# A change to a kernel

A Trainium2 kernel in raw Bass. Each change is traced through the code before it is run; then its result is given, and at the end why.

## The kernel

This version passes the check below. Parts that the changes do not touch are left out, as marked.

~~~python
from contextlib import ExitStack
import concourse.bass as bass
from concourse import mybir
F32 = mybir.dt.float32
BF16 = mybir.dt.bfloat16
I32 = mybir.dt.int32
I16 = mybir.dt.int16
ALU = mybir.AluOpType
ACT = mybir.ActivationFunctionType
X = mybir.AxisListType.X
RMAX = bass.bass_isa.ReduceOp.max
P = 128
D = 128
NT = 32
KEYS = 77
HEADS = 16
# ... lines 17 to 20 left out
BLK = 512
NBLK = NTOK // BLK
TB = BLK // P
MAGIC = 12582912.0
# ... lines 25 to 30 left out
class Sems:
    def __init__(self, nc, ctx, stage):
        self.nc, self.stage, self.made = nc, stage, []
        ctx.callback(self.clear)
    def one(self, name):
        self.made.append(self.nc.alloc_semaphore(f"{self.stage}_{name}"))
        return self.made[-1]
# ... lines 38 to 42 left out
class Chain:
    def __init__(self, eng, sem):
        self.eng, self.sem, self.n = eng, sem, 0
# ... lines 46 to 49 left out
def constants(nc, t, d):
    with ExitStack() as ctx:
# ... lines 52 to 64 left out
        def _(pool):
# ... lines 66 to 88 left out
            step(pool.memset(t["eps_ln"][:], 1e-5))
# ... lines 90 to 94 left out
            step(pool.affine_select(out=t["tri"][:], in_=t["tri"][:], compare_op=ALU.is_ge, fill=0.0, base=-1, pattern=[[1, P]], channel_multiplier=-1))
        @block.scalar
        def _(sc):
            sc.wait_ge(loads, 64)
# ... lines 99 to 111 stand in the diff
        self.shift = ctx.enter_context(nc.sbuf_tensor(stage + "_shift", [P, NT], F32))
    def chunk_of(self, b):
        return next(c for c, at in enumerate(self.at) if at.stop >= (b + 1) * TB)
    def stats(self, v, c):
        at = self.at[c]
        for n in range(at.start, at.stop):
            v.bn_stats(self.st[:, n, :], self.t["x"][:, n * P:(n + 1) * P]).then_inc(self.stat, 1)
        for n in range(at.start, at.stop):
            v.wait_ge(self.stat, n + 1)
            v.bn_aggr(self.mv[:, n, :], self.st[:, n, :]).then_inc(self.var_ready, 1)
    def root(self, sc, c):
        at = self.at[c]
        sc.wait_ge(self.var_ready, at.stop)
        sc.activation(self.rstd[:, at], self.mv[:, at, 1], ACT.Sqrt, bias=self.t["eps_ln"][:]).then_inc(self.rooted, 1)
    def scales(self, v, c):
        at = self.at[c]
        v.wait_ge(self.rooted, c + 1)
        v.reciprocal(self.rstd[:, at], self.rstd[:, at]).then_inc(self.recip, 1)
        v.wait_ge(self.recip, c + 1)
        v.scalar_tensor_tensor(self.shift[:, at], self.mv[:, at, 0], -1.0, self.rstd[:, at], ALU.mult, ALU.mult).then_inc(self.scaled, 1)
    def centre(self, eng, e, b):
# ... lines 133 to 135 left out
        for i in range(TB):
            if self.who[i] == e:
                n = b * TB + i
                xb, rstd, shift = self.t["x"][:, n * P:(n + 1) * P], self.rstd[:, n:n + 1], self.shift[:, n:n + 1]
# ... lines 140 to 144 left out
    def turn(self, pe, b):
        for sem in self.normed.values():
            pe.wait_ge(sem, b + 1)
        if b >= self.banks:
            pe.wait_ge(self.kept, b - self.banks + 1)
        for i in range(TB):
            ins = pe.transpose(self.t["ps"][:, self.bank + b % self.banks, i * P:(i + 1) * P], self.dst(b * TB + i), self.t["ident"][:])
        ins.then_inc(self.turned, 1)
    def keep(self, sc, b):
        sc.wait_ge(self.turned, b + 1)
        sc.activation(self.t["xnT"][:, b * BLK:(b + 1) * BLK], self.t["ps"][:, self.bank + b % self.banks, :], ACT.Copy).then_inc(self.kept, 1)
def two_blocks(a):
    return lambda n: a[n // TB % 2][:, n % TB * P:(n % TB + 1) * P]
def concat_linear(nc, t, d):
    WB = 32
    NW = 9 * P // WB
    with ExitStack() as ctx:
        s = Sems(nc, ctx, "l0x")
        norm = Norm(nc, ctx, t, "l0x", s, two_blocks(t["stage"]), ("pool", "pool", "pool", "act"))
        loads, summed, mean_ready, mixed, mixed_kept, linear, residual = (
# ... lines 165 to 169 left out
        ps, w = t["ps"], t["wstat"]
# ... lines 171 to 224 left out
        def _(pe):
# ... lines 226 to 230 left out
            def linears(b):
# ... lines 232 to 236 left out
                for i in range(TB):
                    n = b * TB + i
                    dst = ps[:, 2 + b % 4, i * P:(i + 1) * P]
# ... lines 240 to 265 left out
def norm_project(nc, t, d, layer, bias_qk=False, row_any=None):
    CH = 8
# ... lines 268 to 273 left out
        turned, kept, q_made, q_kept = s.one("turned"), s.one("kept"), s.one("q_made"), s.one("q_kept")
        ps, w = t["ps"], t["wstat"]
        st = ctx.enter_context(nc.sbuf_tensor(layer + "_np_st", [P, NT, 6], F32))
        mv = ctx.enter_context(nc.sbuf_tensor(layer + "_np_mv", [P, NT, 2], F32))
        rstd = ctx.enter_context(nc.sbuf_tensor(layer + "_np_rstd", [P, NT], F32))
        shift = ctx.enter_context(nc.sbuf_tensor(layer + "_np_shift", [P, NT], F32))
# ... lines 280 to 283 left out
            def stats(c):
                for n in range(c * CH, (c + 1) * CH):
                    v.bn_stats(st[:, n, :], t["x"][:, n * P:(n + 1) * P]).then_inc(stat, 1)
                for n in range(c * CH, (c + 1) * CH):
                    v.wait_ge(stat, n + 1)
                    v.bn_aggr(mv[:, n, :], st[:, n, :]).then_inc(var_ready, 1)
            def scales(c):
                at = slice(c * CH, (c + 1) * CH)
                v.wait_ge(rooted, c + 1)
                v.reciprocal(rstd[:, at], rstd[:, at]).then_inc(recip, 1)
                v.wait_ge(recip, c + 1)
                if row_any is not None:
                    v.tensor_tensor(rstd[:, at], rstd[:, at], row_any[:, at], ALU.mult).then_inc(ranked, 1)
                    v.wait_ge(ranked, c + 1)
                v.scalar_tensor_tensor(shift[:, at], mv[:, at, 0], -1.0, rstd[:, at], ALU.mult, ALU.mult).then_inc(scaled, 1)
# ... lines 299 to 316 left out
            def turn(b):
                pe.wait_ge(normed, b + 1)
                if b >= 2:
                    pe.wait_ge(kept, b - 1)
                for i in range(TB):
                    ins = pe.transpose(ps[:, b % 2, i * P:(i + 1) * P], xn[b % 2][:, i * P:(i + 1) * P], t["ident"][:])
                ins.then_inc(turned, 1)
            def query(b):
                pe.wait_ge(kept, b + 1)
                if b >= 2:
                    pe.wait_ge(q_kept, b - 1)
                pe.matmul(ps[:, 2 + b % 2, :], w[:, 0:128], t["xnT"][:, b * BLK:(b + 1) * BLK], start=True, stop=True).then_inc(q_made, 1)
# ... lines 329 to 337 left out
            def root(c):
                at = slice(c * CH, (c + 1) * CH)
                sc.wait_ge(var_ready, (c + 1) * CH)
                sc.activation(rstd[:, at], mv[:, at, 1], ACT.Sqrt, bias=t["eps_ln"][:]).then_inc(rooted, 1)
            def turn(b):
                sc.wait_ge(turned, b + 1)
                sc.activation(t["xnT"][:, b * BLK:(b + 1) * BLK], ps[:, b % 2, :], ACT.Copy).then_inc(kept, 1)
            def query(b):
                sc.wait_ge(q_made, b + 1)
                sc.activation(t["xnT"][:, b * BLK:(b + 1) * BLK], ps[:, 2 + b % 2, :], fn, **bias(0)).then_inc(q_kept, 1)
# ... lines 348 to 355 left out
def attention(nc, t, d, layer, gate_at, bias_v=False, bias_out=False, masked=False):
    AHEAD = 3
    GK = HG * KEYS
    with ExitStack() as ctx:
# ... lines 360 to 364 left out
        turned, turned_kept, vpad_ready, heads_made, heads_kept, out_made, residual = (
            s.one("turned"), s.one("turned_kept"), s.one("vpad_ready"), s.one("heads_made"), s.one("heads_kept"),
            s.one("out_made"), s.one("residual"))
        ps, w = t["ps"], t["wstat"]
# ... lines 369 to 389 left out
        def _(pool):
# ... lines 391 to 404 left out
            def bias(n):
# ... lines 406 to 423 left out
        def _(pe):
# ... lines 425 to 437 left out
            def turn(n, r):
                if r == 0:
                    pe.wait_ge(normed, n + 1)
                if 4 * n + r >= 2:
                    pe.wait_ge(turned_kept, 4 * n + r - 1)
                for g in range(GROUPS):
                    ins = pe.transpose(ps[0:KEYS, 6 + r % 2, g * P:g * P + P], prob[n % 4][:, HG * g + r, :], t["ident"][:])
                ins.then_inc(turned, 1)
# ... lines 446 to 505 left out
        def _(v):
            def shift(n):
# ... lines 508 to 541 left out
def quantised_ffn(nc, t, d, gate_at, later):
    KB = 352
    NK = NT * KEYS // KB
    C = 3
    W = C * BLK
# ... lines 547 to 549 left out
    with ExitStack() as ctx:
        s = Sems(nc, ctx, "l0f")
        norm = Norm(nc, ctx, t, "l0f", s, two_blocks(t["stage"]), ("pool", "pool", "pool", "act"))
        steps, own_max, all_max, w_turned, w_kept, x_ready, scales = (
# ... lines 554 to 561 stand in the diff
        up, gate = t["l0f_up"], sb("gate", [P, NBLK * W])
        kT, vall, w_later = up[:, 0:NT * KEYS], up[0:KEYS, NT * KEYS:NT * KEYS + NT * P], t["wstat"]
        loads, kl_made, kl_kept, vl_made, vl_kept = s.one("loads"), s.one("kl_made"), s.one("kl_kept"), s.one("vl_made"), s.one("vl_kept")
# ... lines 565 to 570 stand in the diff
            return a[:, j * W:(j + 1) * W]
        def qg(j):
            return at(t["xc"][:].bitcast(I16), j) if j < FIRST else at(qg_more, j - FIRST)
        def qu(j):
            return at(t["xnT"][:].bitcast(I16), j) if j < FIRST else at(qu_more, j - FIRST)
        def whole(j):
            return at(gate[:].bitcast(I32), j)
        def col(k, i):
            return qs[:, 6 * k + i:6 * k + i + 1]
        XS, GATE, H, UP, O = range(5)
        @block.sync
        def _(sp):
            sp.dma_start(w_later[:, 0:512], d[f"{later}_W"]).then_inc(loads, 16)
            sp.dma_start(t["cols"][:, 0:3], d[f"{later}_bqkv"]).then_inc(loads, 16)
        @block.vector
        def _(v):
            step = Chain(v, steps)
            def maximum(k, j, a):
                v.tensor_reduce(maxes[:, k * NBLK + j:k * NBLK + j + 1], a, X, ALU.max, apply_absolute_value=True).then_inc(reduced, 1)
# ... lines 590 to 601 stand in the diff
            def quantise_x(b):
                xb = t["xnT"][:, b * BLK:(b + 1) * BLK]
                step(v.tensor_scalar(xb, xb, col(XS, 3), MAGIC, ALU.mult, ALU.add))
                v.tensor_scalar(xb, xb, MAGIC, col(XS, 2), ALU.subtract, ALU.mult).then_inc(x_ready, 1)
            def gate_max(j):
                v.wait_ge(gate_kept, j + 1)
                maximum(GATE, j, at(gate, j))
            def up_max(j):
                v.wait_ge(up_kept, j + 1)
                maximum(UP, j, at(up, j))
            def quantise_gate(j):
                v.tensor_scalar(qg(j), at(gate, j), col(GATE, 3), None, ALU.mult).then_inc(gate_q, 1)
            def times_sigmoid(j):
                v.wait_ge(sig_whole, j + 1)
                v.scalar_tensor_tensor(at(gate, j), whole(j), 65535.0, qg(j), ALU.min, ALU.mult).then_inc(h_made, 1)
            def h_max(j):
                v.wait_ge(h_made, j + 1)
# ... lines 619 to 676 left out
            step(v.tensor_tensor(col(O, 5), col(O, 4), col(H, 2), ALU.mult))
            step(v.tensor_tensor(col(O, 4), col(H, 2), col(UP, 2), ALU.mult))
# ... lines 679 to 683 left out
            overall(O, 5 * NBLK)
            product_scale(O, 5)
            v.wait_ge(scales, 5)
            raise_o(0)
            step(v.tensor_scalar(col(O, 5), col(O, 2), t["gate"][:, gate_at:gate_at + 1], None, ALU.mult))
            raise_o(1)
            for b in range(NBLK):
# ... lines 691 to 711 stand in the diff
                sc.wait_ge(gate_made, j + 1)
                sc.activation(at(gate, j), ps[:, 3 * (j % 2):3 * (j % 2) + 3, :], ACT.Copy).then_inc(gate_kept, 1)
            def keep_up(j):
                sc.wait_ge(up_made, j + 1)
                sc.activation(at(up, j), ps[:, 3 * (j % 2):3 * (j % 2) + 3, :], ACT.Copy).then_inc(up_kept, 1)
            def sigmoid(j):
                sc.wait_ge(gate_q, j + 1)
                sc.activation(at(gate, j), qg(j), ACT.Sigmoid, scale=col(GATE, 2)).then_inc(sig_made, 1)
            def round_sigmoid(j):
                sc.wait_ge(sig_made, j + 1)
                sc.activation(whole(j), at(gate, j), ACT.Copy, scale=65536.0).then_inc(sig_whole, 1)
            def later_values(b):
                sc.wait_ge(vl_made, b + 1)
                sc.activation(vall[:, b * BLK:(b + 1) * BLK], ps[0:KEYS, 7, :], ACT.Copy).then_inc(vl_kept, 1)
# ... lines 726 to 744 left out
            sc.wait_ge(scales, 3)
            for j in range(NBLK):
                sc.activation(qu(j), at(up, j), ACT.Copy, scale=col(UP, 3)).then_inc(up_q, 1)
            sc.wait_ge(scales, 4)
            for j in range(NBLK - BY_ACT, NBLK):
                sc.activation(qg(j), at(gate, j), ACT.Copy, scale=col(H, 3)).then_inc(h_q_act, 1)
            sc.wait_ge(up_q, NBLK)
            for c in range(NK):
                sc.wait_ge(kl_made, c + 1)
# ... lines 754 to 763 stand in the diff
                for i in range(C):
                    ins = pe.transpose(ps[:, 2 + b, i * P:(i + 1) * P], wraw[:, (b * C + i) * P:(b * C + i + 1) * P], t["ident"][:])
                ins.then_inc(w_turned, 1)
            for b in range(NBLK):
                norm.turn(pe, b)
            pe.wait_ge(w_kept, 3)
            def product(first, j):
# ... lines 771 to 776 stand in the diff
                    pe.wait_ge(gate_kept, j - 1)
                product(C, j).then_inc(gate_made, 1)
            for j in range(NBLK):
                if j < 2:
                    pe.wait_ge(gate_kept, NBLK - 1 + j)
# ... lines 782 to 788 stand in the diff
                        pe.wait_ge(kl_kept, b)
                    pe.matmul(ps[:, 6, 0:KB], w_later[:, 128:256], t["ctxT"][:, b * KB:(b + 1) * KB], start=True, stop=True).then_inc(kl_made, 1)
                if b >= 1:
                    pe.wait_ge(vl_kept, b)
                for i in range(TB):
# ... lines 794 to 800 stand in the diff
                for i in range(TB):
                    for c in range(C):
                        at_i = b * W + c * BLK + i * P
# ... lines 804 to 809 stand in the diff
        rows = t["own_rows"]
        ln = Norm(nc, ctx, t, stage + "r", s, lambda n: rows[:, n, 0:D], ("pool", "pool", "pool", "dve" if norm else "act"), ring=False)
# ... lines 812 to 815 left out
        ps, w = t["ps"], t["wstat"]
# ... lines 817 to 820 left out
        raw = ctx.enter_context(nc.sbuf_tensor(stage + "_route_raw", [P, NT, E], F32))
# ... lines 822 to 902 left out
        def _(v):
            step = Chain(v, steps)
            def take(b):
# ... lines 906 to 909 left out
                dst = raw if norm else t["scores"]
# ... lines 911 to 951 left out
def top_two(nc, t, E, gate_at):
    with ExitStack() as ctx:
        s = Sems(nc, ctx, "top2")
        steps, rank_ready, shifted, exp_ready = s.one("steps"), s.one("rank_ready"), s.one("shifted"), s.one("exp_ready")
        def sb(name, shape):
            return ctx.enter_context(nc.sbuf_tensor("top2_" + name, shape, F32))
        rank, work, best = (sb(n, [P, NT, E]) for n in ("rank", "work", "best"))
        one, two = t["hots"]
        v1, v2, first, p1, p2 = (sb(n, [P, NT]) for n in ("v1", "v2", "first", "p1", "p2"))
# ... lines 961 to 995 left out
    CH = NT
    NHI = G
# ... lines 998 to 1013 left out
        consts, table_ready, hi_hot_ready, hi_token_ready, hi_tile_ready, lo_ready, listed = (
            s.one("consts"), s.one("table_ready"), s.one("hi_hot_ready"), s.one("hi_token_ready"), s.one("hi_tile_ready"), s.one("lo_ready"),
            s.one("listed"))
        loads, gate_made, up_made, gelu_ready, up_kept, h_ready, down_made, out_kept, added, x_stored, rows_stored = (
            s.one("loads"), s.one("gate_made"), s.one("up_made"), s.one("gelu_ready"), s.one("up_kept"), s.one("h_ready"), s.one("down_made"),
            s.one("out_kept"), s.one("added"), s.one("x_stored"), s.one("rows_stored"))
# ... lines 1020 to 1023 left out
        def sb(name, shape, dt=F32):
            return ctx.enter_context(nc.sbuf_tensor("topk_" + name, shape, dt))
# ... lines 1026 to 1031 left out
        high, low, found, reached, nextf, ordinal = sb("high", [P, 1]), sb("low", [P, 1]), sb("found", [P, 1]), sb("reached", [P, 3]), sb("nextf", [P, 3]), sb("ordinal", [P, 3])
# ... lines 1033 to 1037 left out
        enough, fewer, sel, hi = sb("enough", [P, E]), sb("fewer", [P, E, NT]), sb("sel", [P, E, NT]), sb("hi", [P, E, NT])
        lo_16 = sb("lo_16", [P, E * NT], BF16)
        iota_lo, iota_hi, tile, token = sb("iota_lo", [P, P]), sb("iota_hi", [P, NHI]), sb("tile", [P, CH], BF16), sb("token", [P, 1])
        lo_table, lo_hot = sb("lo_table", [P, P, CH], BF16), sbs("lo_hot", [P, P, CH], 2, BF16)
        hi_hot, hi_num = sb("hi_hot", [P, E * NT, NHI], BF16), sb("hi_num", [P, E * NT, 2, NHI], BF16)
# ... lines 1043 to 1052 left out
        ps, ident = u["ps"], u["ident"]
# ... lines 1054 to 1063 left out
        cols = lambda b: slice(b * BLK, (b + 1) * BLK)
# ... lines 1065 to 1430 left out
def slot_lists(nc, u, stage, E, NG, two_choices):
    G = u["G"]
    GS = G * P
    RW = D if two_choices else D + E
    NHI = NG * G if two_choices else G
    CH = NT
    NC = 2 if two_choices else E
    with ExitStack() as ctx:
        s = Sems(nc, ctx, stage + "slots")
        steps, sums, iotas, lo_ready, hi_ready, hot_used, listed, hot_step, taken = (
            s.one("steps"), s.one("sums"), s.one("iotas"), s.two("lo_ready"), s.one("hi_ready"), s.two("hot_used"),
            s.two("listed"), s.two("hot_step"), s.two("taken"))
        table_ready = s.one("table_ready")
        rows_ready, stored = s.one("rows_ready"), s.one("stored")
        def sb(name, shape, dt=F32):
            return ctx.enter_context(nc.sbuf_tensor(f"{stage}_slots_{name}", shape, dt))
        rows, zero = u["own_rows"], sb("zero", [P, RW])
        rank = sb("rank", [P, E, NT])
        lo, hi, tile = sb("lo", [P, NC * CH]), sb("hi", [P, NC * CH]), sb("tile", [P, CH])
        iota_lo, iota_hi, iota_e, iota_g = sb("iota_lo", [P, P]), sb("iota_hi", [P, NHI]), sb("iota_e", [P, E]), sb("iota_g", [P, NG])
# ... lines 1451 to 1458 stand in the diff
            groups, first, ones_e = sb("groups", [P, E]), sb("first", [P, E]), sb("ones_e", [P, E])
            begun = sb("begun", [P, NG, E + 1])
            picked = sb("picked", [P, NT, E])
            eid = sb("eid", [P, NG])
        ps = u["ps"]
# ... lines 1464 to 1480 left out
        def _(sp):
            by_tile = lambda a: a.rearrange("(n p) f -> p n f", p=P)
            sp.wait_ge(iotas, 1)
            if not two_choices:
                sp.dma_start(by_tile(u["sum_rows"]), zero[:, 0:D].unsqueeze(1).broadcast_to([P, NT + TB, D])).then_inc(stored, 16)
                sp.wait_ge(rows_ready, 1)
            sp.dma_start(by_tile(u["rows"][NTOK:NTOK + BLK, :]), zero[:].unsqueeze(1).broadcast_to([P, TB, RW])).then_inc(stored, 16)
# ... lines 1488 to 1490 left out
        def _(sc):
            sc.wait_ge(iotas, 2)
            sc.activation(lo_table[:], iota_lo[:].unsqueeze(2).broadcast_to([P, P, CH]), ACT.Copy).then_inc(table_ready, 1)
            def take(j, p):
# ... lines 1495 to 1502 stand in the diff
            pe.matmul(ps[:, 1, 0:W], u["tri"][:], flat(sel), start=True, stop=True).then_inc(sums, 1)
            pe.matmul(ps[:, 2, 0:W], u["ones"][:], flat(sel), start=True, stop=True).then_inc(sums, 1)
            def product(p):
# ... lines 1506 to 1512 stand in the diff
            product(1)
        @block.vector
        def _(v):
# ... lines 1516 to 1518 left out
            if two_choices:
                v.wait_ge(iotas, 8)
                step(v.tensor_scalar(groups[:], rank[:, :, NT - 1], 1.0 / GS, (GS - 1.0) / GS - 0.5 + 0.5 / GS, ALU.mult, ALU.add))
                step(v.tensor_scalar(groups[:], groups[:], MAGIC, MAGIC, ALU.add, ALU.subtract))
# ... lines 1523 to 1535 stand in the diff
                step(v.scalar_tensor_tensor(rank[:], first[:].unsqueeze(2).broadcast_to([P, E, NT]), float(GS), rank[:], ALU.mult, ALU.add))
                for c, hot in enumerate(u["hots"]):
                    step(v.tensor_tensor(picked[:], hot[:], rank[:].rearrange("p e n -> p n e"), ALU.mult))
# ... lines 1539 to 1559 stand in the diff
            step(v.scalar_tensor_tensor(slot[:], slot[:], -1.0, none[:], ALU.add, ALU.add))
            step(v.tensor_copy(u["slots"][:, 0:NG * G], slot[:]))
            v.memset(u["slots"][:, NG * G:], 0)
def chosen_experts(nc, u, d, stage, E, NG, C):
    G = u["G"]
# ... lines 1565 to 1570 left out
    with ExitStack() as ctx:
        s = Sems(nc, ctx, stage)
        up_came, down_came, x_came, y_stored = ([s.one(f"{n}{p}") for p in range(W)] for n in ("up_came", "down_came", "x_came", "y_stored"))
        x_turned, x_kept, made, acted, down_made, y_ready, load_step, table_in = (
            s.one("x_turned"), s.one("x_kept"), s.one("made"), s.one("acted"), s.one("down_made"), s.one("y_ready"),
            s.one("load_step"), s.one("table_in"))
        ps = u["ps"]
        def sbs(name, shape, n):
            return [ctx.enter_context(nc.sbuf_tensor(f"{stage}_g_{name}{p}", shape, F32)) for p in range(n)]
        wu, wd, xg, y = sbs("wu", [P, n_up], W), sbs("wd", [P, width - n_up], W), sbs("xg", [P, G, D], W), sbs("y", [P, G, D], W)
        xgT, h = sbs("xgT", [P, GS], 2), sbs("h", [P, C, GS], 2)
        zero, for_load, warm = (sbs(n, [P, 1], 1)[0] for n in ("zero", "for_load", "warm"))
# ... lines 1583 to 1627 left out
        def _(pe):
            def turn(g):
                pe.wait_ge(x_came[g % W], 16 * G * (g // W + 1))
                if g >= 2:
                    pe.wait_ge(x_kept, g - 1)
                for i in range(G):
                    ins = pe.transpose(ps[:, 6 + g % 2, i * P:(i + 1) * P], xg[g % W][:, i, :], u["ident"][:])
                ins.then_inc(x_turned, 1)
# ... lines 1636 to 1642 left out
            def down(g):
                pe.wait_ge(acted, C * (g + 1))
                pe.wait_ge(down_came[g % W], 16 * (g // W + 1))
                if g >= 2:
                    pe.wait_ge(y_ready, g - 1)
                for i in range(G):
                    for c in range(C):
                        ins = pe.matmul(ps[:, 4 + g % 2, i * P:(i + 1) * P], h[g % 2][:, c, i * P:(i + 1) * P], wd[g % W][:, c * P:(c + 1) * P],
                                        start=(c == 0), stop=(c == C - 1))
                ins.then_inc(down_made, 1)
# ... lines 1653 to 1661 left out
        def _(sc):
            def keep(g):
                sc.wait_ge(x_turned, g + 1)
                if g >= 2:
                    sc.wait_ge(made, C * (g - 1))
                sc.activation(xgT[g % 2][:], ps[:, 6 + g % 2, 0:GS], ACT.Copy).then_inc(x_kept, 1)
# ... lines 1668 to 1702 left out
def combine_project(nc, t, d, layer, later):
    KB = 352
    NK = NT * KEYS // KB
    R = 8
    with ExitStack() as ctx:
        s = Sems(nc, ctx, layer + "c")
        loads, halved, added, stat, var_ready, rooted, recip, scaled, normed, turned, kept = (
            s.one("loads"), s.one("halved"), s.one("added"), s.one("stat"), s.one("var_ready"), s.one("rooted"), s.one("recip"),
            s.one("scaled"), s.one("normed"), s.one("turned"), s.one("kept"))
        q_made, q_squared, q_summed, q_rooted, q_inverted, q_normed, q_turned, q_kept = (
# ... lines 1713 to 1717 left out
        w_later, kl_made, kl_kept, vl_made, vl_kept = s.one("w_later"), s.one("kl_made"), s.one("kl_kept"), s.one("vl_made"), s.one("vl_kept")
        came = [s.one(f"came{r}") for r in range(R)]
        load_step = s.one("load_step")
        ps, w = t["ps"], t["wstat"]
# ... lines 1722 to 1724 left out
        st, mv, rstd, shift = sbs("st", [P, NT, 6], 1)[0], sbs("mv", [P, NT, 2], 1)[0], sbs("rstd", [P, NT], 1)[0], sbs("shift", [P, NT], 1)[0]
# ... lines 1726 to 1731 left out
        at = lambda b: slice(b * TB, (b + 1) * TB)
        cols = lambda n: slice(n * P, (n + 1) * P)
# ... lines 1734 to 1772 left out
            def turn(b):
                pe.wait_ge(normed, b + 1)
                if b >= 2:
                    pe.wait_ge(kept, b - 1)
                for i in range(TB):
                    ins = pe.transpose(ps[:, b % 2, i * P:(i + 1) * P], xn[b % 2][:, i * P:(i + 1) * P], t["ident"][:])
                ins.then_inc(turned, 1)
            def query(b):
                pe.wait_ge(kept, b + 1)
                if b >= 2:
                    pe.wait_ge(q_normed, b - 1)
                for i, n in enumerate(tiles(b)):
                    ins = pe.matmul(ps[:, 2 + b % 2, i * P:(i + 1) * P], t["xnT"][:, cols(n)], w[:, 0:128], start=True, stop=True)
                ins.then_inc(q_made, 1)
# ... lines 1787 to 1837 left out
            def root(b):
                sc.wait_ge(var_ready, TB * (b + 1))
                sc.activation(rstd[:, at(b)], mv[:, at(b), 1], ACT.Sqrt, bias=t["eps_ln"][:]).then_inc(rooted, 1)
            def centre(b):
                sc.wait_ge(scaled, b + 1)
                if b >= 2:
                    sc.wait_ge(turned, b - 1)
                for i, n in enumerate(tiles(b)):
                    ins = sc.activation(xn[b % 2][:, i * P:(i + 1) * P], t["x"][:, cols(n)], ACT.Identity, scale=rstd[:, n:n + 1], bias=shift[:, n:n + 1])
                ins.then_inc(normed, 1)
            def keep(b):
                sc.wait_ge(turned, b + 1)
                sc.activation(t["xnT"][:, b * BLK:(b + 1) * BLK], ps[:, b % 2, :], ACT.Copy).then_inc(kept, 1)
# ... lines 1851 to 1900 left out
            def stats(b):
                for n in tiles(b):
                    v.wait_ge(added, n + 1)
                    v.bn_stats(st[:, n, :], t["x"][:, cols(n)]).then_inc(stat, 1)
                for n in tiles(b):
                    v.wait_ge(stat, n + 1)
                    v.bn_aggr(mv[:, n, :], st[:, n, :]).then_inc(var_ready, 1)
            def scales(b):
                v.wait_ge(rooted, b + 1)
                v.reciprocal(rstd[:, at(b)], rstd[:, at(b)]).then_inc(recip, 1)
                v.wait_ge(recip, b + 1)
                v.scalar_tensor_tensor(shift[:, at(b)], mv[:, at(b), 0], -1.0, rstd[:, at(b)], ALU.mult, ALU.mult).then_inc(scaled, 1)
# ... lines 1913 to 1945 left out
    UP = 5
    with ExitStack() as ctx:
        s = Sems(nc, ctx, stage)
        norm = Norm(nc, ctx, t, stage, s, two_blocks(t["stage"]), ("pool", "pool", "pool", "pool"), bank=5, banks=1)
# ... lines 1950 to 1953 left out
        down_made, residual, gb_ready, biased = s.one("down_made"), s.one("residual"), s.one("gb_ready"), s.one("biased")
        ps = t["ps"]
# ... lines 1956 to 2124 left out
def build(nc, d, out, stages=range(8)):
    with ExitStack() as ctx:
        t = {}
        def sb(name, shape, dt=F32):
            t[name] = ctx.enter_context(nc.sbuf_tensor(f"sb_{name}", shape, dt))
# ... lines 2130 to 2133 left out
        sb("xnT", [P, NTOK])
# ... lines 2135 to 2137 left out
        sb("ident", [P, P])
        sb("identb", [P, P], BF16)
        sb("ones", [P, P])
        sb("eps_ln", [P, 1])
# ... lines 2142 to 2156 left out
        sb("cols", [P, 16])
# ... lines 2158 to 2161 left out
        t["ps"] = ctx.enter_context(nc.psum_tensor("ps", [P, 8, 512], F32))
        def keys_and_values(own, layer):
            return (own.enter_context(nc.sbuf_tensor(layer + "_kT", [P, NT * KEYS], F32)),
                    own.enter_context(nc.sbuf_tensor(layer + "_vall", [KEYS, NT * P], F32)))
# ... lines 2166 to 2171 left out
        def token_choice():
            with ExitStack() as own:
                u = dict(t)
                E = 16
                def sb(name, shape, dt=F32):
                    return own.enter_context(nc.sbuf_tensor(f"l3f_route_{name}", shape, dt))
# ... lines 2178 to 2182 left out
        def routed(stage, E, NG, G, select, norm, experts, two_choices=False):
            with ExitStack() as own:
                u = dict(t)
                u["G"] = G
                def sb(name, shape, dt=F32):
                    return own.enter_context(nc.sbuf_tensor(f"{stage}_route_{name}", shape, dt))
# ... lines 2189 to 2195 left out
                    u["expert_of"] = sb("expert_of", [P, NG], I32)
# ... lines 2197 to 2201 left out
                slot_lists(nc, u, stage, E, NG, two_choices)
                experts(u)
        constants(nc, t, d)
        with ExitStack() as own:
# ... lines 2206 to 2208 left out
            with ExitStack() as weights:
                for name in ("l0f_wraw", "l0f_wT"):
                    u[name] = weights.enter_context(nc.sbuf_tensor(f"sb_{name}", [P, 9 * P], F32))
                if 0 in stages:
                    concat_linear(nc, u, d)
# ... lines 2214 to 2220 stand in the diff
            if 3 in stages:
                PAIR = 2
# ... lines 2223 to 2226 left out
            t["w_later"] = held.enter_context(nc.sbuf_tensor("l3x_w", [P, 512], F32))
# ... lines 2228 to 2231 left out
            if 6 in stages:
                u = dict(t)
                u["kT"], u["vall"], u["wstat"] = t["kT_later"], t["vall_later"], t["w_later"]
# ... lines 2235 to 2238 left out
def laid_out(i):
# ... lines 2240 to 2257 left out
        E, F, _ = w.shape
        return w.reshape(E, F // P, P, D).transpose(0, 2, 1, 3).reshape(E, P, F // P * D)
    def column(b):
        E, F = b.shape
        return b.reshape(E, F // P, P).transpose(0, 2, 1)
    up, gate, down = a["L0_ffn_w_up"], a["L0_ffn_w_gate"], a["L0_ffn_w_down"]
# ... lines 2264 to 2271 left out
    turn = lambda w: w.transpose(0, 2, 1)
# ... lines 2273 to 2285 left out
~~~

## The check

Each version is built for the chip and then run in the instruction-level simulator with its race detector on. The run must end, and the outputs must be finite and agree with the reference within bounds. A version can fail by a data race, a semaphore race, a deadlock, NaN or inf, wrong values, a read of memory that it has not written, or a refusal by the build. The simulator fills memory that was never written with NaN and refuses most reads of bytes that still belong to an earlier tile. The race detector takes semaphore waits and drains, with what follows from them, as order. Queue order serves between TensorE's matmuls and transposes, except in the row-tile case below; on another engine it does not order a compute instruction's write after an earlier compute instruction's read, whatever the distance. It also counts as data races, when nothing orders them, two engines on one PSUM bank and 32-partition quadrant, reads included; two matmuls from different row tiles of one tiling mode into one bank and quadrant; and two Pool instructions in which different Q7 cores both read or both write the same 16 partitions, the cores being counted from each operand's start partition. A wait on an engine's compute instruction covers its earlier compute instructions. Most reads of SBUF or PSUM bytes last written under another tensor's name are refused, padding included.

## Change 1, to the kernel above

~~~diff
--- before.py
+++ after.py
@@ -99,13 +99,16 @@
             sc.activation(t["gate"][:], t["graw"][:], ACT.Tanh).then_inc(gates, 1)
 class Norm:
     CHUNKS = (4, 4, 8, 8, 8)
-    def __init__(self, nc, ctx, t, stage, s, dst, who, bank=0, ring=True, banks=2):
+    def __init__(self, nc, ctx, t, stage, s, dst, who, bank=0, ring=True, banks=2, chunks=CHUNKS, like=None):
         self.t, self.dst, self.who, self.bank, self.ring, self.banks = t, dst, who, bank, ring, banks
-        self.at = [slice(sum(self.CHUNKS[:c]), sum(self.CHUNKS[:c + 1])) for c in range(len(self.CHUNKS))]
+        self.at = [slice(sum(chunks[:c]), sum(chunks[:c + 1])) for c in range(len(chunks))]
         self.stat, self.var_ready, self.rooted, self.recip, self.scaled = (
             s.one("stat"), s.one("var_ready"), s.one("rooted"), s.one("recip"), s.one("scaled"))
         self.normed = {e: s.one(f"normed_{e}") for e in sorted(set(who))}
         self.turned, self.kept = s.one("turned"), s.one("kept")
+        if like is not None:
+            self.st, self.mv, self.rstd, self.shift = like.st, like.mv, like.rstd, like.shift
+            return
         self.st = ctx.enter_context(nc.sbuf_tensor(stage + "_st", [P, NT, 6], F32))
         self.mv = ctx.enter_context(nc.sbuf_tensor(stage + "_mv", [P, NT, 2], F32))
         self.rstd = ctx.enter_context(nc.sbuf_tensor(stage + "_rstd", [P, NT], F32))
@@ -554,8 +557,10 @@
             s.one(n) for n in ("steps", "own_max", "all_max", "w_turned", "w_kept", "x_ready", "scales"))
         gate_made, gate_kept, up_made, up_kept, gate_q, sig_made, sig_whole = (
             s.one(n) for n in ("gate_made", "gate_kept", "up_made", "up_kept", "gate_q", "sig_made", "sig_whole"))
-        h_made, h_q, h_q_act, up_q, o_made, warm, o_raised, o_ready, down_made, residual, magic_ready, reduced = (
-            s.one(n) for n in ("h_made", "h_q", "h_q_act", "up_q", "o_made", "warm", "o_raised", "o_ready", "down_made", "residual", "magic_ready", "reduced"))
+        h_made, h_q, h_q_act, up_q, o_made, found, o_raised, o_ready, down_made, residual, magic_ready, reduced = (
+            s.one(n) for n in ("h_made", "h_q", "h_q_act", "up_q", "o_made", "found", "o_raised", "o_ready", "down_made", "residual", "magic_ready", "reduced"))
+        after = Norm(nc, ctx, t, "l0f_after", Sems(nc, ctx, "l0f_after"), two_blocks(t["stage"]), ("pool", "pool", "pool", "act"), bank=4, chunks=(TB,) * NBLK, like=norm)
+        q_made, q_kept = s.one("q_made"), s.one("q_kept")
         ps, wraw, wT = t["ps"], t["l0f_wraw"], t["l0f_wT"]
         def sb(name, shape, dt=F32):
             return ctx.enter_context(nc.sbuf_tensor("l0f_" + name, shape, dt))
@@ -565,6 +570,7 @@
         FIRST = 2 * NTOK // W
         qg_more, qu_more = (sb(f"{n}_more", [P, (NBLK - FIRST) * W], I16) for n in ("qg", "qu"))
         maxes, qs, magic = sb("maxes", [P, 5 * NBLK]), sb("qs", [P, 32]), sb("magic", [P, 1])
+        root_first, root_warm = sb("root_first", [P, 1]), s.one("root_warm")
         block = ctx.enter_context(nc.Block())
         NCH = len(Norm.CHUNKS)
         def at(a, j):
@@ -590,12 +596,16 @@
             def overall(k, so_far):
                 v.wait_ge(reduced, so_far)
                 v.tensor_reduce(col(k, 0), maxes[:, k * NBLK:(k + 1) * NBLK], X, ALU.max).then_inc(own_max, 1)
+            def highest(k, n):
+                v.wait_ge(all_max, n)
+                v.tensor_reduce(col(k, 1), ps[:, 6, 0:P], X, ALU.max).then_inc(found, 1)
+                v.wait_ge(found, n)
             def own_scale(k, n):
-                v.wait_ge(all_max, n)
+                highest(k, n)
                 step(v.tensor_scalar(col(k, 2), col(k, 1), 1.0 / QMAX, 1e-12, ALU.mult, ALU.max))
                 v.reciprocal(col(k, 3), col(k, 2)).then_inc(scales, 1)
             def product_scale(k, n):
-                v.wait_ge(all_max, n)
+                highest(k, n)
                 step(v.tensor_scalar(col(k, 2), col(k, 1), col(k, 5), 1e-12, ALU.mult, ALU.max))
                 step(v.reciprocal(col(k, 3), col(k, 2)))
                 v.tensor_tensor(col(k, 3), col(k, 3), col(k, 4), ALU.mult).then_inc(scales, 1)
@@ -691,21 +701,16 @@
                 if b + 2 < NBLK:
                     raise_o(b + 2)
                 add(b)
+                v.wait_ge(residual, b + 1)
+                after.stats(v, b)
+                after.scales(v, b)
         @block.gpsimd
         def _(pool):
-            def everywhere(k, n):
-                pool.wait_ge(own_max, n)
-                pool.partition_all_reduce(col(k, 1), col(k, 0), P, RMAX).then_inc(all_max, 1)
             pool.memset(magic[:], -MAGIC).then_inc(magic_ready, 1)
-            pool.wait_ge(magic_ready, 1)
-            pool.partition_all_reduce(qs[:, 31:32], magic[:], P, RMAX).then_inc(warm, 1)
             for b in range(NBLK):
                 norm.centre(pool, "pool", b)
-            everywhere(XS, 1)
-            everywhere(GATE, 2)
-            everywhere(UP, 3)
-            everywhere(H, 4)
-            everywhere(O, 5)
+            for b in range(NBLK):
+                after.centre(pool, "pool", b)
         @block.scalar
         def _(sc):
             def keep_gate(j):
@@ -754,10 +759,27 @@
                 sc.activation(kT[:, c * KB:(c + 1) * KB], ps[:, 6, 0:KB], ACT.Identity, bias=t["cols"][:, 1:2]).then_inc(kl_kept, 1)
                 later_values(c)
             later_values(NBLK - 1)
-            sc.wait_ge(magic_ready, 1)
-            for b in range(NBLK):
+            def lower_o(b):
                 sc.wait_ge(o_raised, b + 1)
                 sc.activation(at(gate, b), at(gate, b), ACT.Identity, bias=magic[:]).then_inc(o_ready, 1)
+            def query(b):
+                sc.wait_ge(q_made, b + 1)
+                sc.activation(t["xnT"][:, b * BLK:(b + 1) * BLK], ps[:, 6 + b % 2, :], ACT.Identity, bias=t["cols"][:, 0:1]).then_inc(q_kept, 1)
+            sc.wait_ge(magic_ready, 1)
+            sc.activation(root_first[:], t["eps_ln"][:], ACT.Sqrt).then_inc(root_warm, 1)
+            lower_o(0)
+            lower_o(1)
+            for b in range(NBLK + 3):
+                if b + 2 < NBLK:
+                    lower_o(b + 2)
+                if b < NBLK:
+                    after.root(sc, b)
+                if 1 <= b <= NBLK:
+                    after.centre(sc, "act", b - 1)
+                if 2 <= b <= NBLK + 1:
+                    after.keep(sc, b - 2)
+                if b >= 3:
+                    query(b - 3)
         @block.tensor
         def _(pe):
             for b in range(3):
@@ -771,6 +793,12 @@
                 for c in range(C):
                     ins = pe.matmul(ps[:, 3 * (j % 2) + c, :], wT[:, (first + c) * P:(first + c + 1) * P], t["xnT"][:, j * BLK:(j + 1) * BLK], start=True, stop=True)
                 return ins
+            def everywhere(k, n):
+                pe.wait_ge(own_max, n)
+                if n >= 2:
+                    pe.wait_ge(found, n - 1)
+                pe.matmul(ps[:, 6, 0:P], col(k, 0).broadcast_to([P, P]), t["ident"][:], start=True, stop=True).then_inc(all_max, 1)
+            everywhere(XS, 1)
             for j in range(NBLK):
                 pe.wait_ge(x_ready, j + 1)
                 if j >= 2:
@@ -782,7 +810,12 @@
                 else:
                     pe.wait_ge(up_kept, j - 1)
                 product(0, j).then_inc(up_made, 1)
+                if j == 0:
+                    everywhere(GATE, 2)
+            everywhere(UP, 3)
+            everywhere(H, 4)
             pe.wait_ge(loads, 32)
+            pe.wait_ge(found, 4)
             for b in range(NBLK):
                 if b < NK:
                     if b >= 1:
@@ -794,7 +827,9 @@
                     n = b * TB + i
                     ins = pe.matmul(ps[0:KEYS, 7, i * P:(i + 1) * P], t["ctxT"][:, n * KEYS:(n + 1) * KEYS], w_later[:, 256:384], start=True, stop=True)
                 ins.then_inc(vl_made, 1)
-            for b in range(NBLK):
+            pe.wait_ge(kl_kept, NK)
+            everywhere(O, 5)
+            def down(b):
                 pe.wait_ge(o_ready, b + 1)
                 if b >= 4:
                     pe.wait_ge(residual, b - 3)
@@ -804,6 +839,26 @@
                         ins = pe.matmul(ps[:, b % 4, i * P:(i + 1) * P], gate[:, at_i:at_i + P], wT[:, (2 * C + c) * P:(2 * C + c + 1) * P],
                                         start=(c == 0), stop=(c == C - 1))
                 ins.then_inc(down_made, 1)
+            def query(b):
+                pe.wait_ge(after.kept, b + 1)
+                if b == 0:
+                    pe.wait_ge(found, 5)
+                elif b == 1:
+                    pe.wait_ge(vl_kept, NBLK)
+                else:
+                    pe.wait_ge(q_kept, b - 1)
+                pe.matmul(ps[:, 6 + b % 2, :], w_later[:, 0:128], t["xnT"][:, b * BLK:(b + 1) * BLK], start=True, stop=True).then_inc(q_made, 1)
+            for b in range(NBLK):
+                down(b)
+                if b >= 2:
+                    after.turn(pe, b - 2)
+                if b >= 3:
+                    query(b - 3)
+            after.turn(pe, NBLK - 2)
+            query(NBLK - 3)
+            after.turn(pe, NBLK - 1)
+            query(NBLK - 2)
+            query(NBLK - 1)
 def route_scores(nc, t, d, stage, E, norm):
     with ExitStack() as ctx:
         s = Sems(nc, ctx, stage + "r")
@@ -1451,8 +1506,9 @@
         token, spare_row = sb("token", [P, 1]), sb("spare_row", [P, NG * G])
         lo_hot = [sb(f"lo_hot{p}", [P, P, CH], BF16) for p in range(2)]
         lo_table, lo_16 = sb("lo_table", [P, P, CH], BF16), sb("lo_16", [P, NC * CH], BF16)
-        hi_hot, hi_num = [sb(f"hi_hot{p}", [P, NHI, CH], BF16) for p in range(2)], [sb(f"hi_num{p}", [P, 2, NHI, CH], BF16) for p in range(2)]
-        hi_table, hi_16, tile_16 = sb("hi_table", [P, NHI, CH], BF16), sb("hi_16", [P, NC * CH], BF16), sb("tile_16", [P, CH], BF16)
+        hi_hot, hi_num = [sb(f"hi_hot{p}", [P, CH, NHI], BF16) for p in range(2)], [sb(f"hi_num{p}", [P, CH, 2, NHI], BF16) for p in range(2)]
+        hi_table, tile_table = sb("hi_table", [P, CH, NHI], BF16), sb("tile_table", [P, CH, NHI], BF16)
+        hi_wide, hi_spread, hi_found = [sb(f"hi_wide{p}", [P, CH, NHI], BF16) for p in range(2)], s.one("hi_spread"), s.one("hi_found")
         nums = sb("nums", [P, NG * G, 2])
         slot, none = sb("slot", [P, NG * G]), sb("none", [P, NG * G])
         if two_choices:
@@ -1495,8 +1551,11 @@
                 sc.wait_ge(listed[p], j + 1)
                 sc.activation(nums[:].rearrange("p h k -> p k h"), ps[:, 4, 0:2 * NHI].rearrange("p (k h) -> p k h", k=2), ACT.Copy).then_inc(taken[p], 1)
             sc.wait_ge(iotas, 6)
-            sc.activation(hi_table[:], iota_hi[:].unsqueeze(2).broadcast_to([P, NHI, CH]), ACT.Copy).then_inc(table_ready, 1)
-            sc.activation(tile_16[:], tile[:], ACT.Copy).then_inc(table_ready, 1)
+            sc.activation(hi_table[:], iota_hi[:].unsqueeze(1).broadcast_to([P, CH, NHI]), ACT.Copy).then_inc(table_ready, 1)
+            sc.activation(tile_table[:], tile[:].unsqueeze(2).broadcast_to([P, CH, NHI]), ACT.Copy).then_inc(table_ready, 1)
+            for p in range(2):
+                sc.wait_ge(hi_found, 1)
+                sc.activation(hi_wide[p][:], hi[:, p * CH:(p + 1) * CH].unsqueeze(2).broadcast_to([P, CH, NHI]), ACT.Copy).then_inc(hi_spread, 1)
             take(0, 1)
         @block.tensor
         def _(pe):
@@ -1506,7 +1565,7 @@
                 pe.wait_ge(lo_ready[p], 1)
                 pe.wait_ge(hi_ready, 2 * p + 2)
                 for i in range(CH):
-                    ins = pe.matmul(ps[:, 4, 0:2 * NHI], lo_hot[p][:, :, i], hi_num[p][:, :, :, i].rearrange("p k h -> p (k h)"),
+                    ins = pe.matmul(ps[:, 4, 0:2 * NHI], lo_hot[p][:, :, i], hi_num[p][:, i, :, :].rearrange("p k h -> p (k h)"),
                                     start=(p == 0 and i == 0), stop=(p == 1 and i == CH - 1))
                 ins.then_inc(listed[p], 1)
             product(0)
@@ -1523,13 +1582,6 @@
                 step(v.memset(ones_e[:], 1.0))
                 step(v.tensor_tensor_scan(first[:], ones_e[:], groups[:], 0.0, ALU.mult, ALU.add))
                 step(v.tensor_tensor(first[:], first[:], groups[:], ALU.subtract))
-                step(v.memset(begun[:], 0.0))
-                step(v.tensor_tensor(begun[:, :, 0:E], iota_g[:].unsqueeze(2).broadcast_to([P, NG, E]),
-                                     first[:].unsqueeze(1).broadcast_to([P, NG, E]), ALU.is_ge))
-                step(v.tensor_tensor(u["of_expert"][:], begun[:, :, 0:E], begun[:, :, 1:E + 1], ALU.subtract))
-                step(v.tensor_tensor(begun[:, :, 0:E], u["of_expert"][:], iota_e[:].unsqueeze(1).broadcast_to([P, NG, E]), ALU.mult))
-                step(v.tensor_reduce(eid[:], begun[:, :, 0:E], X, ALU.add))
-                step(v.tensor_copy(u["expert_of"][:], eid[:]))
             step(v.tensor_tensor(flat(rank), flat(rank), ps[:, 2, 0:W], ALU.subtract))
             step(v.tensor_tensor(flat(rank), flat(rank), ps[:, 1, 0:W], ALU.add))
             if two_choices:
@@ -1539,21 +1591,29 @@
                     step(v.tensor_reduce(lo[:, c * NT:(c + 1) * NT], picked[:], X, ALU.add))
                 v.tensor_copy(u["dest"][:], lo[:])
             step(v.tensor_scalar(hi[:], lo[:], 1.0 / P, -0.5 + 0.5 / P, ALU.mult, ALU.add))
-            step(v.tensor_scalar(hi[:], hi[:], MAGIC, MAGIC, ALU.add, ALU.subtract))
-            step(v.tensor_copy(hi_16[:], hi[:]))
+            v.tensor_scalar(hi[:], hi[:], MAGIC, MAGIC, ALU.add, ALU.subtract).then_inc(hi_found, 1)
+            v.wait_ge(hi_found, 1)
             step(v.scalar_tensor_tensor(lo_16[:], hi[:], -float(P), lo[:], ALU.mult, ALU.add))
             v.wait_ge(table_ready, 3)
             def low(p):
                 v.tensor_tensor(lo_hot[p][:], lo_table[:], lo_16[:, p * CH:(p + 1) * CH].unsqueeze(1).broadcast_to([P, P, CH]),
                                 ALU.is_equal).then_inc(lo_ready[p], 1)
             def high(p):
-                step(v.tensor_tensor(hi_hot[p][:], hi_table[:], hi_16[:, p * CH:(p + 1) * CH].unsqueeze(1).broadcast_to([P, NHI, CH]), ALU.is_equal))
-                v.tensor_scalar(hi_num[p][:, 0, :, :], hi_hot[p][:], token[:], None, ALU.mult).then_inc(hi_ready, 1)
-                v.tensor_tensor(hi_num[p][:, 1, :, :], hi_hot[p][:], tile_16[:].unsqueeze(1).broadcast_to([P, NHI, CH]), ALU.mult).then_inc(hi_ready, 1)
+                v.wait_ge(hi_spread, p + 1)
+                step(v.tensor_tensor(hi_hot[p][:], hi_table[:], hi_wide[p][:], ALU.is_equal))
+                v.tensor_scalar(hi_num[p][:, :, 0, :], hi_hot[p][:], token[:], None, ALU.mult).then_inc(hi_ready, 1)
+                v.tensor_tensor(hi_num[p][:, :, 1, :], hi_hot[p][:], tile_table[:], ALU.mult).then_inc(hi_ready, 1)
             low(0)
             high(0)
             low(1)
             high(1)
+            step(v.memset(begun[:], 0.0))
+            step(v.tensor_tensor(begun[:, :, 0:E], iota_g[:].unsqueeze(2).broadcast_to([P, NG, E]),
+                                 first[:].unsqueeze(1).broadcast_to([P, NG, E]), ALU.is_ge))
+            step(v.tensor_tensor(u["of_expert"][:], begun[:, :, 0:E], begun[:, :, 1:E + 1], ALU.subtract))
+            step(v.tensor_tensor(begun[:, :, 0:E], u["of_expert"][:], iota_e[:].unsqueeze(1).broadcast_to([P, NG, E]), ALU.mult))
+            step(v.tensor_reduce(eid[:], begun[:, :, 0:E], X, ALU.add))
+            step(v.tensor_copy(u["expert_of"][:], eid[:]))
             v.wait_ge(taken[1], 1)
             step(v.scalar_tensor_tensor(slot[:], nums[:, :, 1], float(P), nums[:, :, 0], ALU.mult, ALU.add))
             step(v.scalar_tensor_tensor(none[:], slot[:], 0.0, spare_row[:], ALU.is_equal, ALU.mult))
@@ -2214,7 +2274,6 @@
                 if 1 in stages:
                     quantised_ffn(nc, u, d, 4, "l1x")
             if 2 in stages:
-                norm_project(nc, u, d, "l1x", bias_qk=True)
                 attention(nc, u, d, "l1x", 1, bias_v=True, bias_out=True)
         with ExitStack() as held:
             t["maskall"] = held.enter_context(nc.sbuf_tensor("l3x_maskall", [P, NT * KEYS], BF16))
~~~

### Trace

1. Hunks in order.
 - `Norm`: new `chunks` and `like`. With `like`, it keeps its own semaphores and shares `st`, `mv`, `rstd`, `shift`.
 - Ffn setup: `warm` becomes `found`; a second norm `after` (bank 4, two banks, eight chunks of 4); `q_made`, `q_kept`; `root_first` [P,1]; `root_warm`.
 - Ffn vector: `highest` reduces `ps[:, 6, 0:P]`; `after.stats` and `after.scales` follow each `add(b)`.
 - Ffn Pool: the all-reduces go; `after.centre` is added.
 - Ffn scalar: a pipelined tail of `lower_o`, root, centre, keep, query.
 - Ffn tensor: `everywhere` as a matmul into bank 6; `down`, `after.turn` (banks 4, 5), `query` (banks 6, 7).
 - `slot_lists`: the hi tables become [P, CH, NHI]; `hi_wide`, `tile_table`, `hi_spread`, `hi_found` are new; the `begun` chain moves later.
 - `build`: `norm_project` for l1x is removed.

2. `Norm` chunks. `(TB,) * NBLK` is eight fours, so `at[c]` is 4c..4c+4 and `chunk_of(b)` gives b (b=0: stop 4; b=3: 16; b=7: 32). `after` has fresh semaphores: `stat` and `var_ready` reach 4, 16, 32 at chunks 0, 3, 7, matching `n + 1` and `at.stop`. `rooted`, `recip`, `scaled` reach c+1.

3. Are the shared statistics overwritten while the first norm still reads them? The first write is `bn_stats` after `v.wait_ge(residual, 1)`, which follows the first block's add, whose input is `down(0)`. PE issues `down(0)` after every `norm.turn`, and those wait for both `normed` semaphores, so Pool and ScalarE have finished reading `rstd` and `shift`. The same chain covers `t["stage"]` for `after.centre` on blocks 0 and 1. Closed.

4. Cross-partition maximum. `pe.matmul(ps[:, 6, 0:P], col(k, 0).broadcast_to([P, P]), t["ident"][:], ...)` gives out[i,j] = sum over p of col[p]·ident[p,j] = col[j]. Each row holds all 128 maxima, and the X reduction leaves the overall maximum in each partition. Both operands are fp32 in SBUF, the output is 512 bytes in one bank, and the vector input is a single PSUM tensor. All other terms are finite times zero. The stationary operand has step 0 along the free dimension and its partitions come from dim 0. Legal and right.

5. Bank 6. The XS matmul follows the norm turns (banks 0, 1) and the weight turns (2 to 4); products use 0 to 5. Call n waits `found` n-1, and `found` n comes after VectorE's read. The key projection starts after `pe.wait_ge(found, 4)`. NK = 32·77/352 = 7, and `pe.wait_ge(kl_kept, NK)` asks for 7, which the printed `for c in range(NK)` supplies, before the O matmul. `query(0)` waits `found` 5. Bank 7's last value product is read by ScalarE before `vl_kept` 8, which `query(1)` awaits; `query(2)` waits `q_kept` 1. No two engines meet in banks 6 or 7.

6. Does PE block on a maximum that needs later PE work? `everywhere(GATE, 2)` stands after `product(0, 0)` and needs `own_max` 2. All eight gate products are already issued, and `gate_kept` depends only on them. UP stands after all up products. H needs sigmoid work, not PE. Before the change, ScalarE already waited for `scales` 4 before taking keys, so PE waiting for `found` 4 first adds no cycle. VectorE's exact call order is in left-out lines; nothing printed makes `overall(GATE, ...)` follow `up_max(1)`.

7. Deadlock in the tail, by hand. Before its loop VectorE does `raise_o(0)` and `raise_o(1)`, and ScalarE lowers both.
 - b=0: VectorE raises 2, ScalarE lowers 2. PE `down(0)` has `o_ready` 1; add and stats bring `var_ready` 4; ScalarE `root(0)`; VectorE `scales(0)`.
 - b=1: raise and lower 3; `down(1)`; `root(1)`; ScalarE centres block 0.
 - b=2: `down(2)` has `o_ready` 3 from the first trip; `root(2)`; centre 1; keep 0 waits `turned` 1, which PE issues after `down(2)` with `normed_act` 1 present.
 - b=3: PE `down(3)`, `turn(1)` with `normed_act` 2 from ScalarE trip 2, `query(0)` with `kept` 1. ScalarE then does root 3, centre 2, keep 1, query 0.
 - b=4: `down(4)` needs `residual` 1. `turn(2)` needs `kept` 1 and centre 2; `query(1)` needs `kept` 2 from trip 3. Centre 3 needs `turned` 2 at most.
 - End: ScalarE trip 8 does centre 7, keep 6, query 5. PE `turn(6)` needs `normed_act` 7 (trip 7), `query(5)` needs `kept` 6 (trip 7) and `q_kept` 4 (trip 6), `turn(7)` needs centre 7 (trip 8). Trip 9: keep 7, query 6; trip 10: query 7. PE's `query(7)` needs `kept` 8 and `q_kept` 6 (trip 9). It drains.

8. PSUM in the tail. Downs use banks 0 to 3 and VectorE reads them; `down(4)` reuses bank 0 after `residual` 1. Turns use 4 and 5, last holding up product 7. That was read by ScalarE's `keep_up`, earlier on the engine whose `o_ready` PE awaits. `turn(2)` waits `kept` 1. Disjoint and ordered.

9. `xnT` holds `qu(0..4)` as int16. `after.keep(0)` overwrites it. Is `qu` still needed? The O maximum is found before `raise_o(0)`, so all eight O products exist by `own_max` 5, and `lower_o` and `down` use only `gate`. The body of `raise_o` is left out; its name and `at(gate, b)` in `lower_o` point to work on `gate`. No printed line reads `qu` there. The in-place query write waits `q_made` b+1, after PE read the block.

10. Removing `norm_project`. The query is now `w_later[:, 0:128]` times `xnT`, with bias `cols[:, 0:1]`. Both came in on `loads` 32, which PE awaited before `kl_made`, so ScalarE is covered through it. `w_later` is `t["wstat"]`, the same tensor the removed stage used. Statistics read `x` after `residual` b+1, and centres follow `scaled`.

11. Pool and warm-up. Pool fills `magic`, and ScalarE waits `magic_ready` before using it. `root_first` is written and never read; `eps_ln` comes from the constants stage.

12. `slot_lists`. The moved `begun` lines sit outside `if two_choices`, where `begun` is defined. Is the other mode built? `lo` is written in the printed code only under `two_choices`, and the unconditional `hi` line reads it, so the passing kernel could not run the other mode. Not a fault here.

13. Hi path. VectorE increments `hi_found` at the rounded `hi`. ScalarE waits 1, writes `hi_wide[0]` and `hi_wide[1]`, and `high(p)` waits `hi_spread` p+1. `table_ready` still totals 3. `hi_num[:, i, :, :]` is 2·NHI contiguous values in the same k, h order, so bank 4 has the same layout. `hi_ready` is 2 then 4. ScalarE reaches `take` only after both spreads, which do not need PE's `product` calls: no cycle. `first`, `iota_g`, `iota_e` are not rewritten before the moved chain, and `step` orders it internally. Growth is three bf16 tables of 64·NHI bytes less small ones; the stage total cannot be formed.

14. Weighing. No fault was met in the printed lines. The riskiest new access is the reuse of bank 6 for the maxima, closed by `pe.wait_ge(found, n - 1)` with `pe.wait_ge(kl_kept, NK)`. The `xnT` overwrite and the routing stage's space rest partly on left-out lines. The forecast is a pass.

Verdict before the run: it passes the check (chance of passing: 82 in 100).

### Result

The version passed the check.

## Why change 1 passed

A near version deadlocked:

~~~text
DeadlockException: Deadlock detected!
simulate(): machine quiescent with 59 timeline(s) still parked — deadlock:
  core 0 I-1092: parked on SemWait { wait: SyncWait { sync_type: semaphore, id: 139, ant_name: Some("l0f_after_scaled"), wait_mode: sem_ge_imm, wait_value: Some(1), wait_reg: None }, receive_overhead_ns: 35 }
  core 0 I-1196: parked on SemWait { wait: SyncWait { sync_type: semaphore, id: 116, ant_name: Some("l0f_gate_made"), wait_mode: sem_ge_imm, wait_value: Some(1), wait_reg: None }, receive_overhead_ns: 8 }
[cut]
~~~

From that version to this one (the hunks that bear on the fault; 6 others are left out):

~~~diff
--- before.py
+++ after.py
@@ -558,6 +558,6 @@
         gate_made, gate_kept, up_made, up_kept, gate_q, sig_made, sig_whole = (
             s.one(n) for n in ("gate_made", "gate_kept", "up_made", "up_kept", "gate_q", "sig_made", "sig_whole"))
-        h_made, h_q, h_q_act, up_q, o_made, warm, o_raised, o_ready, down_made, residual, magic_ready, reduced = (
-            s.one(n) for n in ("h_made", "h_q", "h_q_act", "up_q", "o_made", "warm", "o_raised", "o_ready", "down_made", "residual", "magic_ready", "reduced"))
+        h_made, h_q, h_q_act, up_q, o_made, found, o_raised, o_ready, down_made, residual, magic_ready, reduced = (
+            s.one(n) for n in ("h_made", "h_q", "h_q_act", "up_q", "o_made", "found", "o_raised", "o_ready", "down_made", "residual", "magic_ready", "reduced"))
         after = Norm(nc, ctx, t, "l0f_after", Sems(nc, ctx, "l0f_after"), two_blocks(t["stage"]), ("pool", "pool", "pool", "act"), bank=4, chunks=(TB,) * NBLK, like=norm)
         q_made, q_kept = s.one("q_made"), s.one("q_kept")
@@ -597,10 +597,14 @@
                 v.wait_ge(reduced, so_far)
                 v.tensor_reduce(col(k, 0), maxes[:, k * NBLK:(k + 1) * NBLK], X, ALU.max).then_inc(own_max, 1)
+            def highest(k, n):
+                v.wait_ge(all_max, n)
+                v.tensor_reduce(col(k, 1), ps[:, 6, 0:P], X, ALU.max).then_inc(found, 1)
+                v.wait_ge(found, n)
             def own_scale(k, n):
-                v.wait_ge(all_max, n)
+                highest(k, n)
                 step(v.tensor_scalar(col(k, 2), col(k, 1), 1.0 / QMAX, 1e-12, ALU.mult, ALU.max))
                 v.reciprocal(col(k, 3), col(k, 2)).then_inc(scales, 1)
             def product_scale(k, n):
-                v.wait_ge(all_max, n)
+                highest(k, n)
                 step(v.tensor_scalar(col(k, 2), col(k, 1), col(k, 5), 1e-12, ALU.mult, ALU.max))
                 step(v.reciprocal(col(k, 3), col(k, 2)))
@@ -703,19 +707,9 @@
         @block.gpsimd
         def _(pool):
-            def everywhere(k, n):
-                pool.wait_ge(own_max, n)
-                pool.partition_all_reduce(col(k, 1), col(k, 0), P, RMAX).then_inc(all_max, 1)
             pool.memset(magic[:], -MAGIC).then_inc(magic_ready, 1)
-            pool.wait_ge(magic_ready, 1)
-            pool.partition_all_reduce(qs[:, 31:32], magic[:], P, RMAX).then_inc(warm, 1)
             for b in range(NBLK):
                 norm.centre(pool, "pool", b)
             for b in range(NBLK):
                 after.centre(pool, "pool", b)
-            everywhere(XS, 1)
-            everywhere(GATE, 2)
-            everywhere(UP, 3)
-            everywhere(H, 4)
-            everywhere(O, 5)
         @block.scalar
         def _(sc):
@@ -800,4 +794,10 @@
                     ins = pe.matmul(ps[:, 3 * (j % 2) + c, :], wT[:, (first + c) * P:(first + c + 1) * P], t["xnT"][:, j * BLK:(j + 1) * BLK], start=True, stop=True)
                 return ins
+            def everywhere(k, n):
+                pe.wait_ge(own_max, n)
+                if n >= 2:
+                    pe.wait_ge(found, n - 1)
+                pe.matmul(ps[:, 6, 0:P], col(k, 0).broadcast_to([P, P]), t["ident"][:], start=True, stop=True).then_inc(all_max, 1)
+            everywhere(XS, 1)
             for j in range(NBLK):
                 pe.wait_ge(x_ready, j + 1)
@@ -811,5 +811,10 @@
                     pe.wait_ge(up_kept, j - 1)
                 product(0, j).then_inc(up_made, 1)
+                if j == 0:
+                    everywhere(GATE, 2)
+            everywhere(UP, 3)
+            everywhere(H, 4)
             pe.wait_ge(loads, 32)
+            pe.wait_ge(found, 4)
             for b in range(NBLK):
                 if b < NK:
@@ -823,4 +828,6 @@
                     ins = pe.matmul(ps[0:KEYS, 7, i * P:(i + 1) * P], t["ctxT"][:, n * KEYS:(n + 1) * KEYS], w_later[:, 256:384], start=True, stop=True)
                 ins.then_inc(vl_made, 1)
+            pe.wait_ge(kl_kept, NK)
+            everywhere(O, 5)
             def down(b):
                 pe.wait_ge(o_ready, b + 1)
@@ -836,5 +843,5 @@
                 pe.wait_ge(after.kept, b + 1)
                 if b == 0:
-                    pe.wait_ge(kl_kept, NK)
+                    pe.wait_ge(found, 5)
                 elif b == 1:
                     pe.wait_ge(vl_kept, NBLK)
~~~

The easiest place to break is who computes the cross-partition maximum while Pool also serves the second norm. Pool's queue runs in order, and `after.centre(pool, "pool", 0)` needs `after.scaled` 1. That comes only after `v.wait_ge(residual, 1)`, hence after `down(0)`, the O scale and all earlier scales.

The near version put the `after.centre` loop before `everywhere(XS, 1)` on Pool. Its message shows a wait for `l0f_after_scaled` at 1, likely Pool's, and one for `l0f_gate_made` at 1, likely ScalarE's `keep_gate(0)`. The cycle: Pool never reaches the all-reduce, so `all_max` stays 0; VectorE makes no XS scale; `x_ready` stays 0; PE makes no gate product; no residual arrives and `scaled` stays 0.

Here `everywhere` is a PE matmul, with `everywhere(XS, 1)` before the products and `everywhere(O, 5)` before `down`. Pool's remaining centres have nothing behind them that an earlier phase needs. The new PE waits are met too: all gate products precede `everywhere(GATE, 2)`, all up products precede `everywhere(UP, 3)`. Bank 6 is guarded by `pe.wait_ge(found, n - 1)`, `pe.wait_ge(found, 4)`, `pe.wait_ge(kl_kept, NK)` and, in `query(0)`, `pe.wait_ge(found, 5)`.

The deciding rule, from the code and the message: a wait blocks everything behind it on its engine.

On a chip. No chip run of this version is shown, and a pass in the simulator leaves that open.

The trace in hindsight. The forecast was right. Steps 6 and 7 decided it: PE's maxima need only products already issued, and the tail drains. Step 11 passed over the actual danger, the order of Pool's work, with "the all-reduces go" noted only in step 1 and never tied to `after.centre`.

Step 7 is false in "`q_kept` 6 (trip 9)": ScalarE's trip b runs `query(b - 3)`, so `query(5)` brings `q_kept` to 6 in trip 8; only `kept` 8 comes in trip 9. The drain still holds.

Steps 3, 6, 7 (centre 3's need), 9 and 12 lean on left-out lines. The pass settles, for the simulator, the doubts over the `xnT` overwrite and the routing stage's space.

To carry over. When later-phase work is added to an engine's in-order queue, check that nothing behind its first wait is needed, through any other engine, to meet that wait; moving the earlier-phase work to another engine calls for the same check there.
